# A change to a kernel

A Trainium2 kernel in raw Bass. Each change is traced through the code before it is run; then its result is given, and at the end why.

## The inputs

From the reference program:

~~~python
kernel_name = 'mk_prb_d2_jaxref_r4_2d0a06'
~~~

The reference program's inputs, by name, type and shape:

~~~text
L0_attn_seq_embeddings: float32 [8, 1024, 256]
L0_attn_in_proj_w: float32 [1024, 256]
L0_attn_conv_w: float32 [512, 1, 4]
L0_attn_conv_b: float32 [512]
L0_attn_x_proj_w: float32 [96, 512]
L0_attn_dt_proj_w: float32 [512, 64]
L0_attn_dt_proj_b: float32 [512]
L0_attn_A_log: float32 [512, 16]
L0_attn_D: float32 [512]
L0_attn_out_proj_w: float32 [256, 512]
L0_attn_ffn_w1: float32 [1024, 256]
L0_attn_ffn_b1: float32 [1024]
L0_attn_ffn_w2: float32 [256, 1024]
L0_attn_ffn_b2: float32 [256]
L0_ffn_scores: float32 [1024, 8]
L0_ffn_expert_weights: float32 [1024, 2]
L0_ffn_top_experts: int32 [1024, 2]
L0_ffn_w1: float32 [256, 2048]
L0_ffn_w2: float32 [2048, 256]
L1_attn_qkv_w: float32 [256, 768]
L1_attn_qkv_b: float32 [768]
L1_attn_w1_write: float32 [256, 64]
L1_attn_w2_write: float32 [256, 64]
L1_attn_w1_read: float32 [256, 64]
L1_attn_w2_read: float32 [256, 64]
L1_attn_memv_w: float32 [256, 256]
L1_attn_memv_b: float32 [256]
L1_attn_memg_w: float32 [256, 16]
L1_attn_memg_b: float32 [16]
L1_attn_mem_scale: float32 [16]
L1_attn_out_w: float32 [256, 256]
L1_attn_out_b: float32 [256]
L1_attn_J: float32 [6, 6]
L1_attn_decays: float32 [16]
L1_ffn_W1: float32 [1024, 256]
L1_ffn_b1: float32 [1024]
L1_ffn_W2: float32 [256, 1024]
L1_ffn_b2: float32 [256]
L1_ffn_scale: float32 []
~~~

## The kernel

This version passes the check below. Parts that the changes do not touch are left out, as marked.

~~~python
from contextlib import ExitStack
import concourse.bass as bass
from concourse import mybir
F32 = mybir.dt.float32
F32R = mybir.dt.float32r
BF16 = mybir.dt.bfloat16
ALU = mybir.AluOpType
ACT = mybir.ActivationFunctionType
AX_X = mybir.AxisListType.X
P = 128
B, S, D = 8, 1024, 256
NT = S // P
KD = D // P
HALF = 512
NC = S // HALF
TC = HALF // P
DI, NS, DTR, NCONV = 512, 16, 64, 4
MI = DI // P
FF = 1024
MF = FF // P
ME = 2048 // P
H, DH, NG = 16, 16, 8
VC = 2 * (DH + 1)
VW = 64
SLOTS = 3
VP = 32
VC1 = DH + 1
NPQ = 21
FCH = 3
FR = 7 * H
# ... lines 31 to 39 left out
    at, out = 0, {}
# ... lines 41 to 47 left out
def ring_plan(units, orders=None):
    plan, owner, turn = {}, {}, {"a": {}, "v": {}}
    for name, _, drainers in units if orders is None else ():
        for who in drainers:
# ... lines 52 to 54 left out
        for who, order in orders.items():
# ... lines 56 to 58 left out
    for n, (name, banks, drainers) in enumerate(units):
        need = {"a": 0, "v": 0}
        for bank in banks:
            for who, k in owner.get(bank, {}).items():
                need[who] = max(need[who], k)
        mine = {who: turn[who][name] for who in drainers}
        for bank in banks:
            owner[bank] = mine
        assert name not in plan
        plan[name] = (banks, n + 1, need, mine)
# ... lines 69 to 88 left out
MD = MI // ND
# ... lines 90 to 93 left out
DECAY_BANKS = (2, 3, 4, 5)
SIDE_BANKS = (6, 7)
MOE_BANKS = (2, 3, 4)
W_SLOTS = 6
# ... lines 98 to 141 left out
    at, out = 0.0, []
    for i in range(NH + 2):
        at = max(at, float(i * STEPS))
        for unit in side_units(i):
# ... lines 146 to 152 left out
def put(table, at, task, end=NH * STEPS):
# ... lines 154 to 209 left out
    for unit in prelude_units() + [u for u, _, _ in SIDE]:
# ... lines 211 to 217 left out
def max_chunks():
    return [(it, ch) for it in range(NT) for ch in range(it // TC + 1)]
def exp_chunks():
    return [(jt, ch) for ch in range(NC) for jt in range(TC * (ch + 1))]
def max_width(it, ch):
# ... lines 223 to 237 stand in the diff
        width = 2 * exp_width(jt, ch)
        if at + width > RING_COLS:
            at = 0
        need = max([n // 2 + 1 for n, (a, w, _) in enumerate(plan) if n >= len(plan) - 24 and a < at + width
                    and at < a + w], default=0)
        plan.append((at, width, need))
        at += width
    return plan
EXPS_AT = exps_plan()
# ... lines 247 to 421 stand in the diff
    ctx = ExitStack()
    with ctx:
        def sb(name, shape, dt=F32, where=ctx):
            return where.enter_context(nc.sbuf_tensor(name, shape, dt))
        def sem(name):
            return ctx.enter_context(nc.semaphore(name))
# ... lines 428 to 431 left out
        def place(at, *buffers):
# ... lines 433 to 460 left out
        xm1, delta1, du1, h0, _ = place(
            par1_at, ("xm1", [P, MI, HALF]), ("delta1", [P, MI, HALF]), ("du1", [P, MI, HALF]), ("h0", [P, MF, HALF]))
        yT, _ = place(raw_at, ("yT", [P, MI, HALF]))
        moe2, moe_h, _ = place(par1_at, ("moe2", [P, ME, D]), ("moe_h", [P, 3, HALF]))
        moe1, _ = place(par1_at + 3 * MI * HALF * 4, ("moe1", [P, KD, ME * P]))
        xm, delta, du, gate = (xm0, xm1), (delta0, delta1), (du0, du1), (gate0, gate1)
# ... lines 467 to 469 left out
        (w_l1, x_row, xn1, xT, ident_b, mask_b, ln1_stats, ln1_mv, ln1_rstd, l1_at) = place(
            arena_at, ("w_l1", [P, W_COLS - L0_COLS]), ("x_row", [P, NT, D]), ("xn1", [P, NT, D]),
            ("xT", [P, 2, KD, S + 1]), ("ident_b", [P, P], BF16), ("mask_b", [P, P], BF16),
            ("ln1_stats", [P, NT, 6]), ("ln1_mv", [P, NT, 2]), ("ln1_rstd", [P, NT]))
        assert arena_at + 4 * (W_COLS - L0_COLS) <= after_scan
        def weight(name, k=None):
            a, b = W_AT[name]
            v = w_l0[:, a:b] if b <= L0_COLS else w_l1[:, a - L0_COLS:b - L0_COLS]
# ... lines 478 to 492 stand in the diff
            ("feat_r", [P, TC, NPQ * H]), ("gsum", [FR, FCH, 1 + HALF]))
        linesT, jlines, _ = place(lines_at, ("linesT", [6 * H, HALF]), ("jlines", [P, TC, H, 6]))
        square, _ = place(lines_at, ("square", [P, TC, 2 * H, 6]))
        prod = xn1[0:FR, 0:FCH * HALF // D, :].rearrange("p a d -> p (a d)").rearrange("p (c n) -> p c n", c=FCH)
        g1, g2, h_at = place(body_at, ("g1", [P, KD, FF]), ("g2", [P, MF, D]))
        h1, _ = place(h_at, ("h1", [P, MF, HALF]))
        zT, _ = place(h_at, ("zT", [P, KD, S]))
        ps = ctx.enter_context(nc.psum_tensor("ps", [P, 8, 512], F32))
# ... lines 501 to 563 left out
        ring_filled = sem("ring_filled")
        drained_a = sem("drained_a")
        drained_v = sem("drained_v")
        xn_done = sem("xn_done")
# ... lines 568 to 573 stand in the diff
        outer_done = sem("outer_done")
        lines_read = sem("lines_read")
        lines_sq = sem("lines_sq")
        lines_sqrt = sem("lines_sqrt")
# ... lines 578 to 600 left out
        def claim(plan, unit):
            banks, _, need, _ = plan[unit]
# ... lines 603 to 607 left out
        def full(eng, plan, unit):
            banks, ready, _, _ = plan[unit]
            eng.wait_ge(ring_filled, ready)
            return ps[:, banks[0]:banks[-1] + 1, :].rearrange("p b n -> p (b n)")
        def drained(eng, plan, unit, who):
            eng.wait_ge(drained_a if who == "a" else drained_v, plan[unit][3][who])
# ... lines 614 to 633 left out
        def wide(ap, middle):
# ... lines 635 to 649 left out
        def _(sp):
# ... lines 651 to 697 left out
            sp.wait_ge(x_kept, 16 * B)
            end_round(sp, 1, leader=True)
            plan = L1_PLAN
            sp.wait_ge(setup1_p, 1)
            for task in SP_ORDER:
# ... lines 703 to 721 stand in the diff
                        for who in "av":
                            drained(sp, plan, ("qk", n // 4, i, NC - 1), who)
# ... lines 724 to 730 stand in the diff
                            j = 2 * (n % 4) + half
                            for r, part in enumerate(order):
                                src = hi if part == "h" else lo
                                row = 64 * half + DH * r
                                sp.dma_start(dst[row:row + DH, slot, :].bitcast(F32),
                                             src[DH * j:DH * (j + 1), :].bitcast(F32)).then_inc(signal[slot], 16)
                elif kind == "maxima":
                    for who in "av":
                        drained(sp, plan, ("mt", n), who)
                    for row, part in ((48, neg_hi), (49, neg_lo)):
                        sp.dma_start(qs[row:128:64, n % SLOTS, :].bitcast(F32).rearrange("h (i t) -> h i t", i=NT),
                                     part.bitcast(F32)).then_inc(neg_in[n % SLOTS], 16)
                elif kind == "resid":
                    if n:
                        sp.wait_ge(out_left, 16 * (NT // 2) * n)
                    sp.dma_start(x_row[:, :, :], resid[n + 1].rearrange("(t p) d -> p t d", p=P)).then_inc(resid_in, 16)
# ... lines 747 to 754 left out
        def _(pe):
            mm, tp = nc.tensor.matmul, nc.tensor.transpose
# ... lines 757 to 762 left out
            def side(unit):
                kind, j = unit[0], unit[1]
                bank = claim(L0_PLAN, unit)
                half = slice((j % NC) * HALF, (j % NC + 1) * HALF)
# ... lines 767 to 947 left out
            def dense(unit):
# ... lines 949 to 968 left out
                elif kind == "pb":
                    t, w = unit[2], weight("tb", KD)
                    for k in range(KD):
                        mm(bank[:, 0:D], xT[:, b % 2, k, tokens(t)], w[:, k, 0:D], start=(k == 0), stop=(k == KD - 1),
                           skip_group_check=True)
# ... lines 974 to 1000 left out
                elif kind == "zt":
                    c, k = unit[2:]
                    pe.wait_ge(z_done, NG * (b + 1))
                    for tt in range(TC):
                        last = tp(bank[:, tt * P:(tt + 1) * P], z[:, b % 2, TC * c + tt, k * P:(k + 1) * P], ident)
                elif kind == "wo":
                    w = weight("out", KD)
                    drained(pe, plan, ("zt", b, 2 * unit[2] // TC, KD - 1), "a")
                    for j in range(2):
                        t = 2 * unit[2] + j
                        for k in range(KD):
# ... lines 1012 to 1036 stand in the diff
                                  stop=(m == MF - 1))
                last.then_inc(ring_filled, 1)
            for unit in PE_ORDER:
                if unit[0] in ("sm", "mt", "st", "pv", "ot"):
                    attend(unit)
# ... lines 1042 to 1045 left out
        def _(act):
            def f(out_, in_, func, **kw):
                return nc.scalar.activation(out_, in_, func, **kw)
# ... lines 1049 to 1056 left out
            def norm_tile(b, t):
                act.wait_ge(scale_done, b + 1)
                act.wait_ge(offset_done, b + 1)
                f(x_row0[:, t, :], x_row0[:, t, :], ACT.Identity, scale=ln_rstd[:, t:t + 1],
                  bias=ln_shift[:, t:t + 1]).then_inc(norm_done, 1)
# ... lines 1062 to 1152 left out
            banks = len(DECAY_BANKS)
            for k in range(NH * STEPS):
# ... lines 1155 to 1166 left out
                f(state_bank(k), delta[j % 2][:, e * MD + d, :], ACT.Exp,
                  scale=neg_a[:, (e * MD + d) * NS + n:(e * MD + d) * NS + n + 1]).then_inc(decay_done, 1)
# ... lines 1169 to 1175 left out
            for task in ACT_ORDER:
                kind, n = task[0], task[1]
                if kind == "st":
                    both = full(act, plan, task).rearrange("p (i n) -> p i n", i=2)[:, :, 0:exp_width(*task[2:])]
                    at, width, used = EXPS_AT[EXP_AT[task[1:]]]
                    if used:
                        act.wait_ge(pt_read, used)
                    f(exps[:, at:at + width].rearrange("p (i n) -> p i n", i=2), both, ACT.Exp,
                      scale=float(DH) ** -0.5).then_inc(drained_a, 1)
                elif kind == "mt":
                    bank = full(act, plan, task)
                    if n:
                        act.wait_ge(neg_in[(n - 1) % SLOTS], 32 * ((n - 1) // SLOTS + 1))
                    f(neg_hi, bank[0:2 * NT, 0:P], ACT.Copy, scale=-1.0).then_inc(drained_a, 1)
                elif kind == "turn":
                    ch = task[2]
                    act.wait_ge(pt_read, UNITS // 2 * n + (TC // 2 if ch == 0 else UNITS // 2))
                    if n and ch == 0:
                        full(act, plan, ("ot", n - 1))
                    f(oT[:, ch * HALF:(ch + 1) * HALF], ps[:, PV_BANK, :], ACT.Copy).then_inc(oT_done, 1)
# ... lines 1196 to 1201 stand in the diff
                elif kind == "qk":
                    i, c = task[2:]
                    bank = full(act, plan, task)
                    for g in range(4 * n - SLOTS, 4 * n) if n and i + c == 0 else ():
                        act.wait_ge(q_in[g % SLOTS], loads(g, True))
                        act.wait_ge(k_in[g % SLOTS], loads(g, False))
                    col = 2 * i + n % 2
                    f((q_hi, k_hi)[i][:, c * HALF:(c + 1) * HALF], bank, ACT.Identity,
                      bias=param("qkb")[:, col:col + 1]).then_inc(drained_a, 1)
# ... lines 1211 to 1245 left out
        def _(dve):
# ... lines 1247 to 1374 left out
            scale, rate = param("scale"), param("decay")[0:FR, :]
            by_head = "p (h d) -> p h d"
            def attend(e):
                kind, g = e[0], e[1]
                h = 2 * (g % NG)
                if kind == "sm":
                    it, ch = e[2:]
# ... lines 1382 to 1402 left out
            for task in DVE_ORDER:
# ... lines 1404 to 1406 left out
                elif kind == "stats":
                    dve.wait_ge(x_loaded, 16 * (b + 1))
                    for t in (2 * task[2], 2 * task[2] + 1):
                        V.bn_stats(ln1_stats[:, t, :], xn1[:, t, :]).then_inc(stats_seen, 1)
                elif kind == "spread":
# ... lines 1412 to 1415 left out
                    V.tensor_scalar(ln1_rstd[:, :], ln1_mv[:, :, 1], EPS, None, ALU.add).then_inc(ln_var, 1)
                elif kind == "inverse":
                    dve.wait_ge(ln_sqrt, b + 1)
                    link("v", V.reciprocal(ln1_rstd[:, :], ln1_rstd[:, :]))
                elif kind == "normal":
# ... lines 1421 to 1426 stand in the diff
                    drained(dve, plan, task, "a")
                    V.scalar_tensor_tensor((q_lo, k_lo)[i][:, half], bank, param("qkb")[:, col:col + 1],
                                           (q_hi, k_hi)[i][:, half].bitcast(F32), ALU.add, ALU.subtract)\
                        .then_inc(drained_v, 1)
                elif kind == "pa":
# ... lines 1432 to 1435 left out
                    V.tensor_tensor(into[:, :, 0:DH], bank[:, 0:D].rearrange(by_head, h=H),
                                    param("vb").rearrange(by_head, h=H), ALU.add).then_inc(vals_done, 1)
                    V.tensor_tensor(gate_in[:, t, :], bank[:, 448:464], param("mgb"), ALU.add).then_inc(drained_v, 1)
# ... lines 1439 to 1467 left out
                elif kind == "fw":
# ... lines 1469 to 1473 left out
                        V.tensor_copy(gsum[:, ch, 0:1], gsum[:, ch, HALF:HALF + 1]).then_inc(gsum_set, 1)
                    dve.wait_ge(gsum_set, (b * NC + c) * FCH + ch + 1)
                    V.tensor_tensor_scan(gsum[:, ch, 1:], rate.broadcast_to([FR, HALF]), bank[0:FR, :],
                                         gsum[:, ch, 0:1], ALU.mult, ALU.add).then_inc(drained_v, 1)
                elif kind == "fr":
# ... lines 1479 to 1485 stand in the diff
                        .then_inc(drained_v, 1)
                elif kind == "ms":
                    tiles = slice(TC * task[2], TC * (task[2] + 1))
                    V.tensor_tensor(mem_in[:, tiles, :],
                                    full(dve, plan, task)[:, 0:TC * H].rearrange("p (t h) -> p t h", t=TC),
                                    wide(param("mscale"), TC), ALU.mult).then_inc(drained_v, 1)
                elif kind == "gate":
                    c = task[2]
                    tiles = slice(TC * c, TC * (c + 1))
                    dve.wait_ge(sig_done, NC * b + c + 1)
                    link("v", V.tensor_scalar(mem_in[:, tiles, :], mem_in[:, tiles, :], 1.0, None, ALU.add))
                    link("v", V.scalar_tensor_tensor(mem_in[:, tiles, :], gate_in[:, tiles, :], 1.0, mem_in[:, tiles, :],
                                                     ALU.add, ALU.mult))
                    link("v", V.reciprocal(mem_in[:, tiles, :], mem_in[:, tiles, :]))
                    link("v", V.tensor_reduce(gate8[:, tiles], mem_in[:, tiles, :], AX_X, ALU.add))
                    link("v", V.tensor_scalar(gate8[:, tiles], gate8[:, tiles], 1.0 / H, None, ALU.mult))
                    for t in range(TC * c, TC * (c + 1)):
# ... lines 1503 to 1516 stand in the diff
                elif kind == "o":
                    t = TC * task[2] + task[3]
                    bank = full(dve, plan, task)
                    dve.wait_ge(biased, b + 1)
                    V.tensor_tensor(x_row[:, t, :], bank[:, 0:D], x_row[:, t, :], ALU.add).then_inc(drained_v, 1)
                elif kind == "wo":
# ... lines 1523 to 1526 left out
                    V.tensor_tensor(both, bank.rearrange("p (t d) -> p t d", t=2), both, ALU.add).then_inc(drained_v, 1)
            end_round(dve, 2)
        @block.gpsimd
        def _(pool):
            G = nc.gpsimd
            def row_task(task):
                kind, j, i = task
                if kind == "du":
# ... lines 1535 to 1538 left out
                    pair = slice(i * MD, (i + 1) * MD)
# ... lines 1540 to 1576 left out
            for task in POOL_ORDER:
                kind, n = task[0], task[1]
                if kind == "select":
                    jt, ch = task[2:]
                    width = exp_width(jt, ch)
# ... lines 1582 to 1688 left out
    resid = nc.dram_tensor("resid", (B + 1, S, D), F32, kind="Internal").ap()
# ... lines 1690 to 1692 left out
~~~

## The check

Each version is built for the chip and then run in the instruction-level simulator with its race detector on. The run must end, and the outputs must be finite and agree with the reference within bounds. A version can fail by a data race, a semaphore race, a deadlock, NaN or inf, wrong values, a read of memory that it has not written, or a refusal by the build. The simulator fills memory that was never written with NaN and refuses most reads of bytes that still belong to an earlier tile. The race detector takes semaphore waits and drains, with what follows from them, as order. Queue order serves between TensorE's matmuls and transposes, except in the row-tile case below; on another engine it does not order a compute instruction's write after an earlier compute instruction's read, whatever the distance. It also counts as data races, when nothing orders them, two engines on one PSUM bank and 32-partition quadrant, reads included; two matmuls from different row tiles of one tiling mode into one bank and quadrant; and two Pool instructions in which different Q7 cores both read or both write the same 16 partitions, the cores being counted from each operand's start partition. A wait on an engine's compute instruction covers its earlier compute instructions. Most reads of SBUF or PSUM bytes last written under another tensor's name are refused, padding included.

## Change 1, to the kernel above

~~~diff
--- before.py
+++ after.py
@@ -223,15 +223,11 @@
     return min(HALF, (it + 1) * P - ch * HALF)
 def exp_width(jt, ch):
     return min(HALF, (ch + 1) * HALF - jt * P)
-MAX_LEAD = 16
-PV_LAG = 2
 UNITS = len(exp_chunks())
 ROW = NG * UNITS
 PAIRS = B * NG
 RING_COLS = 4 * S + HALF
 EXPS = [(g, jt, ch) for g in range(PAIRS) for jt, ch in exp_chunks()]
-PE_SHARE = 1.4
-TICK = 2.5
 def exps_plan():
     plan, at = [], 0
     for _, jt, ch in EXPS:
@@ -247,175 +243,213 @@
 EXP_AT = {e: n for n, e in enumerate(EXPS)}
 def last_exp(g):
     return ("st", g, NT - 1, NC - 1)
-def attention_times():
-    out = []
-    for g in range(PAIRS):
-        for k, (it, ch) in enumerate(max_chunks()):
-            out.append((g * UNITS + k - MAX_LEAD, ("sm", g, it, ch)))
-        out.append((g * UNITS + UNITS - 1 - MAX_LEAD + 2.25, ("mt", g)))
-        for k, (jt, ch) in enumerate(exp_chunks()):
-            u = g * UNITS + k
-            out.append((u + 0.5, ("st", g, jt, ch)))
-            if jt % 2:
-                out.append((u + PV_LAG + 0.75, ("pv", g, jt, ch)))
-        out.append((g * UNITS + UNITS - 1 + PV_LAG + 3.1, ("ot", g)))
-    return out
-def dense_units():
-    out = []
-    def add(name, cost, floor, *after):
-        out.append((name, cost, floor, after))
-    for b in range(B + 1):
-        first = b * ROW
-        if b:
-            for c in range(NC):
-                for k in range(KD):
-                    add(("zt", b - 1, c, k), 0.44, first + 8.0, *((("ms", b, NC - 1), 0),) if b < B else ())
-            for i in range(NT // 2):
-                add(("wo", b - 1, i), 1.72, first + 8.0, (("zt", b - 1, NC - 1, KD - 1), 0.9))
-        if b == B:
-            break
+WIDE_BANKS = ([4, 5], [6, 7])
+DENSE_BANKS = ([0], [1], [3])
+PV_BANK = 2
+SCORES = {P: 0.26, 2 * P: 0.32, 3 * P: 0.37, HALF: 0.43}
+LENGTH = {"xt": 0.55, "qk": 1.8, "pa": 1.6, "pb": 1.35, "lt": 0.5, "jw": 0.6, "fw": 0.5, "fr": 0.5, "ms": 2.2,
+          "zt": 0.55, "wo": 1.8, "e1": 0.35, "e2": 0.7, "f1": 1.85, "o": 3.55}
+EMPTY_A = {"xt": 0.61, "qk": 0.69, "pa": 0.55, "pb": 0.24, "lt": 0.6, "jw": 0.49, "zt": 0.6, "f1": 0.69, "mt": 0.27}
+EMPTY_V = {"qk": 0.75, "pa": 0.6, "pb": 0.43, "fw": 1.42, "fr": 0.75, "ms": 0.22, "e1": 0.75, "e2": 0.75, "o": 0.42,
+           "wo": 0.68, "mt": 0.28, "ot": 1.1}
+LEAD = 16
+LAG = 3
+SPANS = {"early": (-40, -26), "late": (-28, 4), "second": (12, 20), "mlp": (16, 90), "close": (8, 16)}
+def layer1_tasks():
+    tasks, before, place = {}, {}, {}
+    def add(engine, unit, length, tick, *after, late=0.06):
+        kind = (engine, unit[0])
+        tasks[(engine,) + unit] = (length, tick, [a for a in after + (before.get(kind),) if a], late)
+        before[kind] = (engine,) + unit
+    def spread(units, first, span):
+        total, at = sum(LENGTH[u[0]] for u in units), 0.0
+        for u in units:
+            place[u] = first + span[0] + (span[1] - span[0]) * at / total
+            at += LENGTH[u[0]]
+    def dense(unit, *after, a=(), v=()):
+        kind = unit[0]
+        add("p", unit, LENGTH[kind], place[unit], *after)
+        if kind in EMPTY_A:
+            add("a", unit, EMPTY_A[kind], place[unit], ("p",) + unit, *a)
+        if kind in EMPTY_V:
+            add("v", unit, EMPTY_V[kind], place[unit], (("a" if kind == "qk" else "p"),) + unit, *v)
+    def tiles(*kind):
+        return [kind + (c, k) for c in range(NC) for k in range(KD)]
+    def project(n):
         for i in range(2):
             for c in range(NC):
-                add(("qk", 2 * b + 1, i, c), 1.72, first + 13.5)
-        for k in range(KD):
-            for c in range(NC):
-                add(("e1", b, k, c), 0.86, first + 14.0, (("ms", b, NC - 1), 2.5))
-        for m in range(MF):
-            add(("f1", b, 0, m), 1.72, first + 16.0, (("e1", b, KD - 1, NC - 1), 0.9))
-        for q in range(MF // 2):
-            add(("e2", b, q), 0.86, first + 16.0, (("e1", b, KD - 1, NC - 1), 0))
-        for c in range(NC):
-            if c:
-                for m in range(MF):
-                    add(("f1", b, c, m), 1.72, first + 16.0, (("o", b, c - 1, TC - 1), 0))
-            for tt in range(TC):
-                add(("o", b, c, tt), 3.44, first + 16.0, (("f1", b, c, MF - 1), 3.6), (("e2", b, MF // 2 - 1), 0.9))
-    return [unit for b in range(B) for unit in before_row(b)] + out
-def before_row(b):
-    first, out = b * ROW, []
-    for c in range(NC):
-        for k in range(KD):
-            out.append((("xt", b, c, k), 0.44, first - 36.0, ()))
-    for i in range(2):
-        for c in range(NC):
-            out.append((("qk", 2 * b, i, c), 1.72, first - 31.0, ((("xt", b, c, KD - 1), 0.8),)))
-    for c in range(NC):
-        last = ("pb", b, TC * (c + 1) - 1)
-        out.append((("lt", b, c), 0.44, first - 30.0, ((last, 3.6),)))
-        out.append((("jw", b, c), 0.5, first - 30.0, ((("lt", b, c), 0.8),)))
-        for ch in range(FCH):
-            out.append((("fw", b, c, ch), 0.3, first - 30.0, ((("jw", b, c), 3.8),)))
-            out.append((("fr", b, c, ch), 0.3, first - 30.0, ((("jw", b, c), 3.8),)))
-        out.append((("ms", b, c), 2.7, first - 30.0, ((("fr", b, c, FCH - 1), 1.6),)))
-    for c in range(NC):
-        for t in range(TC * c, TC * (c + 1)):
-            after = ((("xt", b, NC - 1, KD - 1), 0.8),) + (((("o", b - 1, NC - 1, TC - 1), 0),) if b else ())
-            out.append((("pa", b, t), 1.56, first - 28.0, after))
-            out.append((("pb", b, t), 1.08, first - 28.0, after))
-    return out
-def dense_times():
-    left, done, now = dense_units(), {}, -40.0
-    while left:
-        best, soonest = None, None
-        for unit in left:
-            name, cost, floor, after = unit
-            if any(one not in done for one, _ in after):
-                continue
-            ready = max([floor] + [done[one][1] + lag for one, lag in after])
-            if ready <= now:
-                best = unit
-                break
-            if soonest is None or ready < soonest:
-                soonest = ready
-        if best is None:
-            now = soonest
-            continue
-        left.remove(best)
-        done[best[0]] = (now, now + best[1] / TICK)
-        now += best[1] / PE_SHARE
-    return done
-DENSE = dense_times()
-DENSE_DRAINS = {"xt": "a", "qk": "av", "pa": "av", "pb": "av", "lt": "a", "jw": "a", "fw": "v", "fr": "v", "ms": "v",
-                "zt": "a", "wo": "v", "e1": "v", "e2": "v", "f1": "a", "o": "v"}
-def ends(*name):
-    return DENSE[name][1]
-def engine_orders():
-    pe, act, dve, pool, sp = [], [], [], [], []
-    for at, unit in attention_times():
-        kind = unit[0]
-        pe.append((at, unit))
-        if kind == "sm":
-            dve.append((at + 0.35, unit))
-        elif kind == "mt":
-            act.append((at + 0.3, unit))
-            dve.append((at + 0.6, unit))
-            sp.append((at + 0.9, ("maxima", unit[1])))
-        elif kind == "st":
-            act.append((at + 0.35, unit))
-            if unit[2] // TC == unit[3]:
-                pool.append((at + 0.8, ("select",) + unit[1:]))
-        elif kind == "pv":
-            if unit[2] == TC * (unit[3] + 1) - 1:
-                act.append((at + 0.9, ("turn", unit[1], unit[3])))
-        elif kind == "ot":
-            dve.append((at + 0.4, unit))
-            pool.append((max(at + 1.2, ends("ms", unit[1] // NG, NC - 1) + 2.4), ("join", unit[1])))
-    for g in range(PAIRS):
-        sp.append((g * UNITS - 23.0, ("stack", g)))
-    for unit, (at, end) in DENSE.items():
-        pe.append((at, unit))
-        who = DENSE_DRAINS[unit[0]]
-        if "a" in who:
-            act.append((end + 0.3, unit))
-        if "v" in who:
-            dve.append((end + (0.8 if "a" in who else 0.4), unit))
+                a = [("s", "stack", g) for g in range(max(0, 4 * n - SLOTS), 4 * n)] if i + c == 0 else []
+                dense(("qk", n, i, c), ("a", "xt", n // 2, c, KD - 1), a=a)
+        for g in range(4 * n, 4 * n + 4):
+            add("s", ("stack", g), 8.8, g * UNITS - LEAD - 8, ("v", "qk", n, 1, NC - 1),
+                ("p",) + last_exp(g - SLOTS) if g >= SLOTS else None, late=2.6)
+    def pair(g):
+        b, first = g // NG, g * UNITS
+        for n, (it, ch) in enumerate(max_chunks()):
+            unit, width = ("sm", g, it, ch), max_width(it, ch)
+            add("p", unit, SCORES[width] + (0.2 if it // TC == ch else 0), first + n - LEAD,
+                ("s", "stack", g) if n == 0 else None)
+            add("v", unit, 0.18 + width / 492, first + n - LEAD, ("p",) + unit)
+        place["mt", g] = first + UNITS - LEAD
+        add("p", ("mt", g), 0.27, place["mt", g], ("v", "sm", g, NT - 1, NC - 1))
+        add("a", ("mt", g), EMPTY_A["mt"], place["mt", g], ("p", "mt", g), ("s", "maxima", g - 1) if g else None)
+        add("v", ("mt", g), EMPTY_V["mt"], place["mt", g], ("a", "mt", g))
+        add("s", ("maxima", g), 1.2, place["mt", g], ("v", "mt", g), late=2.0)
+        for n, (jt, ch) in enumerate(exp_chunks()):
+            unit, width, tick, lag = ("st", g, jt, ch), exp_width(jt, ch), first + n, first + n + LAG
+            used = EXPS_AT[EXP_AT[unit[1:]]][2]
+            add("p", unit, SCORES[width], tick, ("s", "maxima", g))
+            add("a", unit, 0.17 + width / 602, tick, ("p",) + unit, ("p", "pv") + EXPS[2 * used - 1] if used else None)
+            last = ("a",) + unit
+            if jt // TC == ch:
+                last = ("g", "select") + unit[1:]
+                add("g", ("select",) + unit[1:], 0.41, tick, ("a",) + unit)
+            if jt % 2:
+                turned = ("a", "turn") + ((g, 0) if ch else (g - 1, NC - 1))
+                add("p", ("pv",) + unit[1:], 0.08 + (exp_width(jt - 1, ch) + width) / 1180, lag, ("a",) + unit, last,
+                    ("v", "pa", b, jt), turned if jt == 1 and g + ch else None)
+            if jt == TC * (ch + 1) - 1:
+                add("a", ("turn", g, ch), 0.6, lag, ("p", "pv") + unit[1:], ("p", "ot", g - 1) if g and not ch else None)
+        add("p", ("ot", g), 0.9, first + UNITS + LAG, ("a", "turn", g, NC - 1))
+        add("v", ("ot", g), EMPTY_V["ot"], first + UNITS + LAG, ("p", "ot", g), ("g", "join", g - 1) if g else None)
+        add("g", ("join", g), 1.35, first + UNITS + LAG, ("v", "ot", g), ("v", "gate", b, NC - 1))
     for b in range(B):
         first = b * ROW
-        sp.append((first - 62.0, ("fetch", b)))
+        spread(tiles("xt", b) + [("qk", 2 * b, i, c) for i in range(2) for c in range(NC)], first, SPANS["early"])
+        spread([u for c in range(NC) for u in
+                [(kind, b, t) for t in range(TC * c, TC * (c + 1)) for kind in ("pa", "pb")] + [("lt", b, c), ("jw", b, c)]
+                + [(kind, b, c, ch) for ch in range(FCH) for kind in ("fw", "fr")] + [("ms", b, c)]],
+               first, SPANS["late"])
+        spread([("qk", 2 * b + 1, i, c) for i in range(2) for c in range(NC)], first, SPANS["second"])
+        spread([(kind, b, r) for kind in ("e1", "e2") for r in range(4)]
+               + [u for c in range(NC) for u in [("f1", b, c, m) for m in range(MF)] + [("o", b, c, t) for t in range(TC)]],
+               first, SPANS["mlp"])
+        spread(tiles("zt", b) + [("wo", b, i) for i in range(NT // 2)], first + ROW, SPANS["close"])
+    for b in range(B):
+        start = place["xt", b, 0, 0]
+        add("s", ("fetch", b), 0.6, start - 20, ("p", "ms", b - 1, NC - 1) if b else None, late=6.0)
         for i in range(NT // 2):
-            dve.append((first - 53.0 + i, ("stats", b, i)))
-            dve.append((first - 47.0 + i, ("normal", b, i)))
-        dve.append((first - 49.0, ("spread", b)))
-        act.append((first - 48.6, ("deviation", b)))
-        dve.append((first - 48.2, ("inverse", b)))
-        sp.append((first - 42.0, ("rows", b)))
-        for t in range(NT):
-            end = ends("pb", b, t)
-            pool.append((end + 0.8, ("outer", b, t)))
-            dve.append((end + 1.5, ("lines", b, t)))
+            add("v", ("stats", b, i), 0.9, start - 18, ("s", "fetch", b))
+        add("v", ("spread", b), 1.5, start - 14, ("v", "stats", b, NT // 2 - 1))
+        add("a", ("deviation", b), 2.8, start - 13, ("v", "spread", b))
+        add("v", ("inverse", b), 0.25, start - 12, ("a", "deviation", b))
+        for i in range(NT // 2):
+            add("v", ("normal", b, i), 0.9, start - 11, ("v", "inverse", b))
+        add("a", ("split", b), 0.33, start - 10, ("v", "normal", b, 0), ("s", "rows", b - 1, 1) if b else None)
+        add("v", ("split", b), 0.33, start - 9, ("a", "split", b))
+        for i in range(2):
+            add("s", ("rows", b, i), 3.8, start - 8, ("v", "split", b), ("p", "e2", b - 1, 3) if b else None,
+                late=3.0)
+        for c, k in [u[2:] for u in tiles("xt", b)]:
+            dense(("xt", b, c, k), ("v", "normal", b, 2 * c + 1), ("p", "f1", b - 2, NC - 1, MF - 1) if b > 1 else None)
+        project(2 * b)
+        project(2 * b + 1)
         for c in range(NC):
-            end = ends("pb", b, TC * (c + 1) - 1)
-            dve.append((end + 1.7, ("square", b, c)))
-            act.append((end + 2.1, ("length", b, c)))
-            dve.append((end + 2.5, ("unit", b, c)))
-            pool.append((end + 3.2, ("feat_r", b, c)))
-            pool.append((ends("jw", b, c) + 0.8, ("feat_w", b, c)))
-            end = ends("ms", b, c)
-            act.append((end + 0.8, ("logistic", b, c)))
-            dve.append((end + 1.2, ("gate", b, c)))
-            act.append((ends("f1", b, c, MF - 1) + 0.7, ("gelu", b, c)))
+            for t in range(TC * c, TC * (c + 1)):
+                n = NT * b + t
+                dense(("pa", b, t), ("a", "xt", b, NC - 1, KD - 1), ("p", "o", b - 1, NC - 1, TC - 1) if b else None,
+                      ("v", "gate", b - 1, NC - 1) if b else None, ("p", "zt", b - 2, NC - 1, KD - 1) if b > 1 else None,
+                      a=[("g", "outer", (n - TC) // NT, (n - TC) % NT)] if n >= TC else [])
+                dense(("pb", b, t), ("p", "pa", b, t))
+                add("g", ("outer", b, t), 1.1, place["pb", b, t], ("a", "pb", b, t),
+                    ("v", "lines", (n - 2) // NT, (n - 2) % NT) if n >= 2 else None)
+                add("v", ("lines", b, t), 1.1, place["pb", b, t], ("g", "outer", b, t))
+            at, n = place["lt", b, c], NC * b + c - 1
+            add("v", ("square", b, c), 1.92, at, ("v", "lines", b, TC * c + TC - 1),
+                ("g", "feat_w", n // NC, n % NC) if n >= 0 else None)
+            add("a", ("length", b, c), 2.9, at, ("v", "square", b, c))
+            add("v", ("unit", b, c), 2.65, at, ("a", "length", b, c))
+            dense(("lt", b, c), ("v", "unit", b, c))
+            dense(("jw", b, c), ("a", "lt", b, c))
+            free = ("p", "fr", b, c - 1, FCH - 1) if c else None
+            add("g", ("feat_r", b, c), 4.4, at, ("v", "unit", b, c), free)
+            add("g", ("feat_w", b, c), 4.4, at, ("a", "jw", b, c), free)
+            for ch in range(FCH):
+                dense(("fw", b, c, ch), ("g", "feat_w", b, c))
+                dense(("fr", b, c, ch), ("g", "feat_r", b, c), ("p", "fw", b, c, ch),
+                      v=[("v", "fw", b, c, ch), ("v", "split", b)] + ([("p", "ms", b, c - 1)] if c else []))
+            dense(("ms", b, c), ("v", "fr", b, c, FCH - 1))
+            add("a", ("logistic", b, c), 0.5, place["ms", b, c], ("v", "ms", b, c))
+            add("v", ("gate", b, c), 2.9, place["ms", b, c], ("a", "logistic", b, c), ("v", "pb", b, TC * c + TC - 1))
+        for kind in ("e1", "e2"):
+            for r in range(4):
+                dense((kind, b, r), ("s", "rows", b, 1), ("p", "ms", b, NC - 1))
+        at = place["e1", b, 0]
+        add("s", ("resid", b), 0.6, at - 10, ("s", "store", b - 1, NT // 2 - 1) if b else None, late=5.0)
+        add("v", ("bias", b), 2.3, at, ("s", "resid", b))
+        for c in range(NC):
+            for m in range(MF):
+                dense(("f1", b, c, m), ("v", "e1", b, 3), ("p", "o", b, 0, TC - 1) if c else
+                      ("p", "wo", b - 1, NT // 2 - 1) if b else None)
+            add("a", ("gelu", b, c), 6.2, place["o", b, c, 0] - 1, ("a", "f1", b, c, MF - 1))
+            for t in range(TC):
+                dense(("o", b, c, t), ("a", "gelu", b, c), ("v", "e2", b, 3), v=[("v", "bias", b)])
+        for c, k in [u[2:] for u in tiles("zt", b)]:
+            dense(("zt", b, c, k), ("g", "join", NG * b + NG - 1), ("p", "o", b, NC - 1, TC - 1),
+                  ("p", "ms", b + 1, NC - 1) if b + 1 < B else None)
         for i in range(NT // 2):
-            sp.append((ends("wo", b, i) + 1.0, ("store", b, i)))
-        loaded = ends("wo", b - 1, NT // 2 - 1) + 1.5 if b else -12.0
-        sp.append((loaded, ("resid", b)))
-        dve.append((loaded + 3.0, ("bias", b)))
-        assert loaded + 3.0 < ends("o", b, 0, 0)
-    return [[unit for _, unit in sorted(one, key=lambda x: x[0])] for one in (pe, act, dve, pool, sp)]
-PE_ORDER, ACT_ORDER, DVE_ORDER, POOL_ORDER, SP_ORDER = engine_orders()
-WIDE_BANKS = [[4, 5], [6, 7]]
-DENSE_BANKS = (0, 1, 3)
-PV_BANK = 2
+            dense(("wo", b, i), ("a", "zt", b, i // 2, KD - 1), v=[("v", "o", b, i // 2, i % 2 * 2 + 1)])
+            add("s", ("store", b, i), 0.6, place["wo", b, i], ("v", "wo", b, i), late=3.0)
+    for g in range(PAIRS):
+        pair(g)
+    return tasks
+def layer1_orders():
+    tasks = layer1_tasks()
+    pools = {"wide": [[0.0, banks] for banks in WIDE_BANKS], "dense": [[0.0, banks] for banks in DENSE_BANKS]}
+    missing, followers, ready, empties, needs = {}, {name: [] for name in tasks}, {}, {}, {}
+    for name in tasks:
+        if name[0] == "p" and name[1] != "pv":
+            empties[name[1:]] = [who for who in "av" if (who,) + name[1:] in tasks]
+            mine = [name] + [(who,) + name[1:] for who in "av"]
+            needs[name] = {a for who in empties[name[1:]] for a in tasks[(who,) + name[1:]][2] if a not in mine}
+            needs[name] -= set(tasks[name][2])
+    for name, (_, _, after, _) in tasks.items():
+        all_of = set(after) | needs.get(name, set())
+        missing[name], ready[name] = len(all_of), 0.0
+        for a in all_of:
+            followers[a].append(name)
+    open_tasks = {e: {n for n in tasks if n[0] == e and not missing[n]} for e in "pavgs"}
+    free, orders, banks, held = {e: 0.0 for e in "pavgs"}, {e: [] for e in "pavgs"}, {}, {}
+    for _ in tasks:
+        best = None
+        for e in "pavgs":
+            for name in open_tasks[e]:
+                start = max(ready[name], free[e])
+                if name in needs:
+                    start = max(start, min(at for at, _ in pools["wide" if name[1] in ("sm", "st", "ot") else "dense"]))
+                choice = (start, tasks[name][1], name)
+                if best is None or choice[:2] < best[:2]:
+                    best = choice
+        start, _, name = best
+        length, _, _, late = tasks[name]
+        end, e, unit = start + length, name[0], name[1:]
+        open_tasks[e].discard(name)
+        free[e] = end
+        orders[e].append(unit)
+        if name in needs:
+            held[unit] = min(pools["wide" if unit[0] in ("sm", "st", "ot") else "dense"], key=lambda pool: pool[0])
+            held[unit][0] = float("inf")
+            banks[unit] = held[unit][1]
+        elif e in "av" and unit in held:
+            empties[unit].remove(e)
+            if not empties[unit]:
+                held.pop(unit)[0] = end + 0.06
+        for one in followers[name]:
+            felt = end + (late if one[0] != e or e == "s" else 0.0)
+            ready[one] = max(ready[one], felt - (tasks[one][0] if name in needs.get(one, ()) else 0.0))
+            missing[one] -= 1
+            if not missing[one]:
+                open_tasks[one[0]].add(one)
+    return orders, banks, max(free.values())
+L1_ORDERS, L1_BANKS, L1_END = layer1_orders()
+PE_ORDER, ACT_ORDER, DVE_ORDER, POOL_ORDER, SP_ORDER = [L1_ORDERS[e] for e in "pavgs"]
 def layer1_units():
-    who = {"sm": "v", "st": "a", "ot": "v", "mt": "av"}
-    out, wide, dense = [], 0, 0
+    out = []
     for unit in PE_ORDER:
-        if unit[0] in ("sm", "st", "ot"):
-            out.append((unit, WIDE_BANKS[wide % len(WIDE_BANKS)], who[unit[0]]))
-            wide += 1
-        elif unit[0] != "pv":
-            out.append((unit, [DENSE_BANKS[dense % len(DENSE_BANKS)]], who.get(unit[0]) or DENSE_DRAINS[unit[0]]))
-            dense += 1
+        if unit in L1_BANKS:
+            out.append((unit, L1_BANKS[unit], "".join(who for who, order in (("a", ACT_SET), ("v", DVE_SET)) if unit in order)))
     return out
+ACT_SET, DVE_SET = set(ACT_ORDER), set(DVE_ORDER)
 L0_PLAN = ring_plan(layer0_units())
 L1_PLAN = ring_plan(layer1_units(), {"a": ACT_ORDER, "v": DVE_ORDER})
 def build(nc, x_in, w_in, p_in, moe1_in, moe2_in, resid, out):
@@ -478,15 +512,14 @@
             return v if k is None else v.rearrange("p (k n) -> p k n", k=k)
         (vals, z, rows, rden, total, smax, smax2, gate_in, mem_in, gate8, qs, ks, q_hi, q_lo, k_hi, k_lo, exps, oT,
          body_at) = place(
-            l1_at, ("vals", [P, 2, NT * H * VC1 + VP - VC1]), ("z", [P, 2, NT, D]), ("rows", [P, S + 2 * D], F32R),
+            l1_at, ("vals", [P, 2, NT * H * VC1 + VP - VC1]), ("z", [P, 2, NT, D]), ("rows", [P, 5, D], F32R),
             ("rden", [P, NT, 2]), ("total", [P, NT, 2, VC1]), ("smax", [P, H, NT]),
             ("smax2", [P, 2, NT - TC, NC]), ("gate_in", [P, NT, H]), ("mem_in", [P, NT, H]), ("gate8", [P, NT]),
             ("qs", [P, SLOTS, S], F32R), ("ks", [P, SLOTS, S], F32R), ("q_hi", [P, S], F32R), ("q_lo", [P, S], F32R),
             ("k_hi", [P, S], F32R), ("k_lo", [P, S], F32R), ("exps", [P, RING_COLS]), ("oT", [P, S]))
-        even, odd, odd_hi = (rows[0:8, 0:S].bitcast(F32), rows[0:8, S:S + D].bitcast(F32),
-                             rows[0:8, S + D:].bitcast(F32))
-        neg_hi, neg_lo = rows[32:32 + 2 * NT, 0:P], rows[32:32 + 2 * NT, P:2 * P]
-        zero_rows = rows[64:66, 0:S]
+        split_hi, split_lo = rows[0:2 * NT + 2, 0, :], rows[96:98 + 2 * NT, 0, :]
+        neg_hi, neg_lo = rows[32:32 + 2 * NT, 0, 0:P], rows[32:32 + 2 * NT, 0, P:]
+        zero_rows = rows[80:82, 0, :]
         pt1, pt2, outer, lines, norm, feat_w, feat_r, gsum, lines_at = place(
             body_at, ("pt1", [P, TC, 2 * 4 * H]), ("pt2", [P, TC, 2 * 4 * H]), ("outer", [P, 2, 2 * H, 4, 4]),
             ("lines", [P, 2, TC, 2 * H, 6]), ("norm", [P, TC * 2 * H]), ("feat_w", [P, TC, NPQ * H]),
@@ -568,6 +601,7 @@
         ln_var = sem("ln_var")
         ln_sqrt = sem("ln_sqrt")
         resid_in = sem("resid_in")
+        split_done = sem("split_done")
         h_read = sem("h_read")
         acc_read = sem("acc_read")
         rows_in = sem("rows_in")
@@ -703,19 +737,21 @@
                 kind, n = task[0], task[1]
                 if kind == "fetch":
                     if n:
-                        sp.wait_ge(rows_in, 160 * n)
+                        sp.wait_ge(split_done, 2 * n)
                         full(sp, plan, ("ms", n - 1, NC - 1))
                     sp.dma_start(xn1[:, :, :], resid[n + 1].rearrange("(t p) d -> p t d", p=P)).then_inc(x_loaded, 16)
                 elif kind == "rows":
-                    sp.wait_ge(xn_done, NT * n + 1)
+                    sp.wait_ge(split_done, 2 * (n + 1))
                     if n:
-                        full(sp, plan, ("e2", n - 1, MF // 2 - 1))
-                        full(sp, plan, ("e1", n - 1, KD - 1, NC - 1))
-                    for r in range(8):
-                        sp.dma_start(even[r:r + 1, (r % 4) * D:(r % 4 + 1) * D], xn1[1 + 2 * r:2 + 2 * r, 0, :])\
+                        full(sp, plan, ("e2", n - 1, 3))
+                        full(sp, plan, ("e1", n - 1, 3))
+                    i = task[2]
+                    for r, part in enumerate((split_hi, split_lo, split_hi)):
+                        sp.dma_start(rows[r:128:32, 1 + i, :].bitcast(F32), part[1 + 8 * i:9 + 8 * i:2, :].bitcast(F32))\
                           .then_inc(rows_in, 16)
-                    sp.dma_start(odd, xn1[2:18:2, 0, :]).then_inc(rows_in, 16)
-                    sp.dma_start(odd_hi[4:8, :], xn1[10:18:2, 0, :]).then_inc(rows_in, 16)
+                    for r, part in enumerate((split_hi, split_hi, split_lo)):
+                        sp.dma_start(rows[r:128:32, 3 + i, :].bitcast(F32), part[2 + 8 * i:10 + 8 * i:2, :].bitcast(F32))\
+                          .then_inc(rows_in, 16)
                 elif kind == "stack":
                     slot = n % SLOTS
                     for i in range(2):
@@ -724,7 +760,8 @@
                     if n >= SLOTS:
                         full(sp, plan, last_exp(n - SLOTS))
                         for row in (48, 112):
-                            sp.dma_start(qs[row:row + 2, slot, :].bitcast(F32), zero_rows.bitcast(F32))\
+                            sp.dma_start(qs[row:row + 2, slot, :].bitcast(F32).rearrange("p (i d) -> p i d", d=D),
+                                         zero_rows.bitcast(F32).unsqueeze(1).broadcast_to([2, S // D, D]))\
                               .then_inc(q_in[slot], 16)
                     for half in range(2):
                         for hi, lo, dst, signal, order in ((q_hi, q_lo, qs, q_in, "hhl"), (k_hi, k_lo, ks, k_in, "hlh")):
@@ -1012,25 +1049,25 @@
                             last = mm(bank[:, j * D:(j + 1) * D], zT[:, k, t * P:(t + 1) * P], w[:, k, :],
                                       start=(j == 0 and k == 0), stop=(j == 1 and k == KD - 1), skip_group_check=True)
                 elif kind == "e1":
-                    k, c = unit[2:]
-                    pe.wait_ge(rows_in, 160 * (b + 1))
-                    last = mm(bank, odd[0:4, k * P:(k + 1) * P], even[0:4, c * HALF:(c + 1) * HALF],
-                              start=True, stop=True)
+                    pe.wait_ge(rows_in, 192 * (b + 1))
+                    part = slice(32 * unit[2], 32 * unit[2] + 3)
+                    for k in range(KD):
+                        last = mm(bank[:, k * D:(k + 1) * D], rows[part, 3, k * P:(k + 1) * P], rows[part, 1, :],
+                                  start=True, stop=True, skip_group_check=True)
                 elif kind == "e2":
-                    q = unit[2]
-                    by_c = even.rearrange("e (r i c) -> e c r i", r=4, c=4)
-                    for j in range(2):
-                        last = mm(bank[:, j * D:(j + 1) * D].rearrange("p (r i) -> p r i", r=4),
-                                  odd_hi[:, j * P:(j + 1) * P], by_c[:, q], start=True, stop=True)
+                    part = slice(32 * unit[2], 32 * unit[2] + 3)
+                    for m in range(MF):
+                        last = mm(bank[:, m * 64:(m + 1) * 64], rows[part, 4, m % 2 * P:(m % 2 + 1) * P],
+                                  rows[part, 2, m // 2::4], start=True, stop=True, skip_group_check=True)
                 elif kind == "f1":
                     c, m = unit[2:]
-                    drained(pe, plan, ("e1", b, KD - 1, NC - 1), "v")
+                    drained(pe, plan, ("e1", b, 3), "v")
                     for k in range(KD):
                         last = mm(bank, g1[:, k, m * P:(m + 1) * P], xT[:, b % 2, k, tokens(TC * c, HALF)],
                                   start=(k == 0), stop=(k == KD - 1))
                 elif kind == "o":
                     c, tt = unit[2:]
-                    drained(pe, plan, ("e2", b, MF // 2 - 1), "v")
+                    drained(pe, plan, ("e2", b, 3), "v")
                     pe.wait_ge(gelu1_done, NC * b + c + 1)
                     for m in range(MF):
                         last = mm(bank[:, 0:D], h1[:, m, tt * P:(tt + 1) * P], g2[:, m, :], start=(m == 0),
@@ -1196,6 +1233,11 @@
                 elif kind == "deviation":
                     act.wait_ge(ln_var, n + 1)
                     f(ln1_rstd[:, :], ln1_rstd[:, :], ACT.Sqrt).then_inc(ln_sqrt, 1)
+                elif kind == "split":
+                    act.wait_ge(xn_done, NT * n + 1)
+                    if n:
+                        act.wait_ge(rows_in, 192 * n)
+                    f(split_hi, xn1[0:2 * NT + 2, 0, :], ACT.Copy).then_inc(split_done, 1)
                 elif kind == "xt":
                     c, k = task[2:]
                     f(xT[:, n % 2, k, tokens(TC * c, HALF)], full(act, plan, task), ACT.Copy).then_inc(drained_a, 1)
@@ -1421,6 +1463,10 @@
                     for t in (2 * task[2], 2 * task[2] + 1):
                         V.tensor_scalar(xn1[:, t, :], xn1[:, t, :], ln1_mv[:, t, 0:1], ln1_rstd[:, t:t + 1],
                                         ALU.subtract, ALU.mult).then_inc(xn_done, 1)
+                elif kind == "split":
+                    dve.wait_ge(split_done, 2 * b + 1)
+                    V.scalar_tensor_tensor(split_lo, xn1[0:2 * NT + 2, 0, :], 1.0, split_hi.bitcast(F32), ALU.mult,
+                                           ALU.subtract).then_inc(split_done, 1)
                 elif kind == "qk":
                     i, c = task[2:]
                     bank, half, col = full(dve, plan, task), slice(c * HALF, (c + 1) * HALF), 2 * i + b % 2
@@ -1479,7 +1525,6 @@
                     c, ch = task[2:]
                     bank = full(dve, plan, task)
                     drained(dve, plan, ("fw", b, c, ch), "v")
-                    dve.wait_ge(rows_in, 160 * (b + 1))
                     if c:
                         full(dve, plan, ("ms", b, c - 1))
                     V.scalar_tensor_tensor(prod[:, ch, :], gsum[:, ch, 0:HALF], rate, bank[0:FR, :], ALU.mult, ALU.mult)\
@@ -1503,14 +1548,13 @@
                         last = V.tensor_scalar(z[:, b % 2, t, :], z[:, b % 2, t, :], gate8[:, t:t + 1], None, ALU.mult)
                     last.then_inc(gates_read, 1)
                 elif kind == "e1":
-                    k, c = task[2:]
-                    half = slice(c * HALF, (c + 1) * HALF)
-                    V.scalar_tensor_tensor(g1[:, k, half], full(dve, plan, task), scale, weight("g1", KD)[:, k, half],
-                                           ALU.mult, ALU.add).then_inc(drained_v, 1)
+                    at = slice(task[2] * D, (task[2] + 1) * D)
+                    V.scalar_tensor_tensor(g1[:, :, at], full(dve, plan, task).rearrange("p (k n) -> p k n", k=KD), scale,
+                                           weight("g1", KD)[:, :, at], ALU.mult, ALU.add).then_inc(drained_v, 1)
                 elif kind == "e2":
-                    q = slice(2 * task[2], 2 * task[2] + 2)
-                    V.scalar_tensor_tensor(g2[:, q, :], full(dve, plan, task).rearrange("p (k n) -> p k n", k=2), scale,
-                                           weight("g2", MF)[:, q, :], ALU.mult, ALU.add).then_inc(drained_v, 1)
+                    at = slice(task[2] * D // 4, (task[2] + 1) * D // 4)
+                    V.scalar_tensor_tensor(g2[:, :, at], full(dve, plan, task).rearrange("p (m n) -> p m n", m=MF), scale,
+                                           weight("g2", MF)[:, :, at], ALU.mult, ALU.add).then_inc(drained_v, 1)
                 elif kind == "bias":
                     dve.wait_ge(resid_in, 16 * (b + 1))
                     V.tensor_tensor(x_row[:, :, :], x_row[:, :, :], wide(param("outb"), NT), ALU.add).then_inc(biased, 1)
~~~

### Trace

1. Hunks in order.
- Constants: the `MAX_LEAD` and `PE_SHARE` groups go.
- Scheduler: `layer1_tasks` and `layer1_orders` replace the timed lists. They give five engine orders and one bank set per unit.
- `layer1_units`: takes banks from `L1_BANKS`, drainers from order membership.
- `rows`: [P, S+2D] becomes [P, 5, D]. `split_hi` is partitions 0..17, `split_lo` 96..113, `neg_hi`/`neg_lo` 32..47, `zero_rows` 80..81, all in slot 0.
- New semaphore `split_done`.
- SP: `fetch` waits on `split_done`; `rows` has two tasks of six DMAs; the zero DMA becomes a broadcast.
- PE: `e1`/`e2` take K=3 operands at partition 32r.
- ACT and DVE: new `split` tasks; DVE `fr` loses its `rows_in` wait; `e1`/`e2` drains are re-sliced.

2. Does `rows` stay inside its space? It was 1536 columns and is 5*256 = 1280, so `place` needs 1024 bytes less. `neg_lo` is `rows[32:48, 0, P:]`, 128 columns, as before. In slot 0 the partitions 0..17, 32..47, 80..81 and 96..113 are disjoint. The DMA writes go to slots 1..4 only. No overlap.

3. Do the row DMAs pick the right tokens? i=0: `part[1:9:2]` is tokens 1,3,5,7 into slot 1, and `part[2:10:2]` is 2,4,6,8 into slot 3. i=1: 9..15 into slot 2, 10..16 into slot 4. The highest is 16 of 18. `rows[r:128:32]` with r=2 is 2, 34, 66, 98: four partitions against four.

4. Is the `e1` product the old one? Before, `even[r]` held token 1+2r in block r%4, so columns r*256.. of g1 got token(2+2r)[k] * token(1+2r)[n]. Now unit r multiplies slot 3 (hi, hi, lo) by slot 1 (hi, lo, hi): hi·hi + hi·lo + lo·hi. Only lo·lo is dropped. The drain writes `g1[:, :, r*256:(r+1)*256]`, with k from `(k n)`. Same result.

5. `e2`: old unit q, half j, gave g2 row 2q+j, columns r*64+i, from the moving element 4i+q. New m = 2q+j uses `m // 2::4` and `m % 2 * P`. For m=7: start 3, step 4, 64 elements, stationary columns 128..255. The drain slice for r=3 is 192..256, and 8*64 = 512 fills one bank.

6. Several `start=True` matmuls fall in one bank. By the PSUM page of the Trainium skill, a first matmul clears bits over the bank and keeps data; each group here is one matmul, so nothing accumulates afterwards. That is safe.

7. Row tiles: unit r runs at row 32r. Could r=0 and r=3 meet in one bank? Inside a unit all matmuls share `part`. Another unit gets that bank only through `claim`, whose `need` comes from `owner[bank]`, a DVE drain count; that drain follows `full`, hence the first matmul. Starts 0/32/64/96 are the positions that the skill's TensorE page names.

8. `split_done` counts. b=0: ACT increments to 1, DVE waits for 1 and increments to 2, SP waits for 2. b=1: ACT waits `rows_in` 192, reachable only after SP saw 2; then 3, DVE waits 3, gives 4. b=7: 15, then 16. No foreign increment meets a wait. `rows_in`: 2 tasks * 6 * 16 = 192 per round, and PE waits `192 * (b + 1)`, the full total.

9. Overwrite of `split_hi` at b=1: ACT waits `rows_in` 192, so the DMA reads are over. `split_lo`: DVE waits for ACT's increment, which follows that wait. Slots 1..4: SP waits `full` on e2 and e1 unit 3 of the previous round, both the last of their kind through the `before` chain. Ordered.

10. Reads of xn1 by the splits: ACT waits `NT * n + 1`, tile 0 normalised. DVE's read of its own earlier write is covered by the wait on ACT. DVE operands: both SBUF inputs start at partition 0 and the output at 96, so the two-input quadrant hazard does not arise.

11. The removed `rows_in` wait in `fr` guarded `prod`, which aliases xn1. SP no longer reads xn1; the splits do. ACT's read is ended by DVE's `split_done` wait, given that `("v", "split", b)` is a predecessor of `fr`. DVE's own read needs more than queue order: `fr` does `drained(... "fw" ...)`, a wait on a DVE instruction. Is split before `fw`? Its tick is start-9, right after normal, while `fw` follows xt, pa, lines, unit and feat_w. The previous `rows` that it needs sits a round earlier, so split comes before `fw` and the wait covers it.

12. `fetch` for n: `split_done >= 2n` covers both readers, and `full(ms n-1)` covers `prod`. The dropped `rows_in` guarded DMA reads of xn1 that no longer exist.

13. Can the new orders deadlock? `layer1_orders` emits a topological order over the declared predecessors. A PE unit is issued only after its drainers' other predecessors (`needs`) and with a free bank pool, so drains cannot be blocked by something later. Waits checked against it:
- qk on stacks 4n-3..4n-1: declared.
- st on `pt_read`: `EXPS[2 * used - 1]` is the used-th pv.
- turn(g,0) on ot(g-1), mt on maxima(g-1), stack on last_exp(g-3): declared.
- resid on the last store, `o` on bias, gelu and e2(3): declared.

14. Is there a cycle between rounds? pa(b+1) needs o(b), which needs f1(b), then wo(b-1), then zt(b-1), then join of round b-1 and ms(b). No edge returns to round b+1. At b=0 and b=7 the conditionals drop missing names.

15. Aliases: g1/g2 over the feature buffers. e1 follows ms(b); pa(b+1) follows the last o(b). zT over h1 and features: zt(b) follows o(b) and ms(b+1); f1(b+1,0) follows wo(b). Every PE edge is felt by ACT and DVE through `full`.

16. `zero_rows` moved to partition 80. The line that zeroes it is left out, as is any partition limit on that writer. The old `odd_hi[0:4]`, read by K=8 matmuls and not written by any printed DMA, points to a clear of the whole buffer, but this is not shown. The waits of pv on `vals_done`, and of outer and lines, are left out as well. The broadcast itself, [2,4,256] onto [2,4,256], moves 1024 elements and keeps the `q_in` count.

17. Weighing: no printed line gives a fault. The riskiest new access is DVE's write of `prod` over the xn1 rows read by split, closed by the `split_done` wait and the `drained` wait on `fw`. The remaining doubt is the unseen clear of `zero_rows` and unseen waits missing from the declared edges, which would be a deadlock. The forecast is a pass.

Verdict before the run: it passes the check (chance of passing: 73 in 100).

### Result

The version passed the check.

## Why change 1 passed

A near version failed with a data race:

~~~text
PsumBankConflict: PSUM bank conflict (core 0): PE WRITE(ps) and the earlier PE WRITE(ps) both use PSUM bank 0, partitions 0-31, and nothing orders them: the earlier instruction is PE instruction #6907 and engine PE is only synchronized with PE instructions through #6884. PSUM collision: two Tensor Engine matmuls from different row tiles (stationary operands at SBUF partitions 0 and 32, tiling mode 32x128) write the same PSUM bank quadrant (partitions 0-127 and 0-127) without ordering. The PE array runs different row tiles of one tiling mode concurrently; on trn2 this is NRT error 1004 (PSUM_COLLISION) at 4 or more fp32 columns per matmul and silently wrong sums at 1-2 columns.
[cut]
~~~

From that version to this one (the hunks that bear on the fault; 4 others are left out):

~~~diff
--- before.py
+++ after.py
@@ -372,19 +372,17 @@
             add("a", ("logistic", b, c), 0.5, place["ms", b, c], ("v", "ms", b, c))
             add("v", ("gate", b, c), 2.9, place["ms", b, c], ("a", "logistic", b, c), ("v", "pb", b, TC * c + TC - 1))
-        for k in range(KD):
-            for c in range(NC):
-                dense(("e1", b, k, c), ("s", "rows", b, 1), ("p", "ms", b, NC - 1))
-        for q in range(MF // 2):
-            dense(("e2", b, q), ("s", "rows", b, 1), ("p", "ms", b, NC - 1))
-        at = place["e1", b, 0, 0]
+        for kind in ("e1", "e2"):
+            for r in range(4):
+                dense((kind, b, r), ("s", "rows", b, 1), ("p", "ms", b, NC - 1))
+        at = place["e1", b, 0]
         add("s", ("resid", b), 0.6, at - 10, ("s", "store", b - 1, NT // 2 - 1) if b else None, late=5.0)
         add("v", ("bias", b), 2.3, at, ("s", "resid", b))
         for c in range(NC):
             for m in range(MF):
-                dense(("f1", b, c, m), ("v", "e1", b, KD - 1, NC - 1), ("p", "o", b, 0, TC - 1) if c else
+                dense(("f1", b, c, m), ("v", "e1", b, 3), ("p", "o", b, 0, TC - 1) if c else
                       ("p", "wo", b - 1, NT // 2 - 1) if b else None)
             add("a", ("gelu", b, c), 6.2, place["o", b, c, 0] - 1, ("a", "f1", b, c, MF - 1))
             for t in range(TC):
-                dense(("o", b, c, t), ("a", "gelu", b, c), ("v", "e2", b, MF // 2 - 1), v=[("v", "bias", b)])
+                dense(("o", b, c, t), ("a", "gelu", b, c), ("v", "e2", b, 3), v=[("v", "bias", b)])
         for c, k in [u[2:] for u in tiles("zt", b)]:
             dense(("zt", b, c, k), ("g", "join", NG * b + NG - 1), ("p", "o", b, NC - 1, TC - 1),
@@ -1052,20 +1050,17 @@
                                       start=(j == 0 and k == 0), stop=(j == 1 and k == KD - 1), skip_group_check=True)
                 elif kind == "e1":
-                    k, c = unit[2:]
                     pe.wait_ge(rows_in, 192 * (b + 1))
-                    for r in range(2):
-                        part = slice(32 * (2 * c + r), 32 * (2 * c + r) + 3)
-                        last = mm(bank[:, r * D:(r + 1) * D], rows[part, 3, k * P:(k + 1) * P], rows[part, 1, :],
+                    part = slice(32 * unit[2], 32 * unit[2] + 3)
+                    for k in range(KD):
+                        last = mm(bank[:, k * D:(k + 1) * D], rows[part, 3, k * P:(k + 1) * P], rows[part, 1, :],
                                   start=True, stop=True, skip_group_check=True)
                 elif kind == "e2":
-                    q = unit[2]
-                    for j in range(2):
-                        for r in range(4):
-                            part, at = slice(32 * r, 32 * r + 3), j * D + r * D // 4
-                            last = mm(bank[:, at:at + D // 4], rows[part, 4, j * P:(j + 1) * P], rows[part, 2, q::4],
-                                      start=True, stop=True, skip_group_check=True)
+                    part = slice(32 * unit[2], 32 * unit[2] + 3)
+                    for m in range(MF):
+                        last = mm(bank[:, m * 64:(m + 1) * 64], rows[part, 4, m % 2 * P:(m % 2 + 1) * P],
+                                  rows[part, 2, m // 2::4], start=True, stop=True, skip_group_check=True)
                 elif kind == "f1":
                     c, m = unit[2:]
-                    drained(pe, plan, ("e1", b, KD - 1, NC - 1), "v")
+                    drained(pe, plan, ("e1", b, 3), "v")
                     for k in range(KD):
                         last = mm(bank, g1[:, k, m * P:(m + 1) * P], xT[:, b % 2, k, tokens(TC * c, HALF)],
@@ -1554,12 +1549,11 @@
                     last.then_inc(gates_read, 1)
                 elif kind == "e1":
-                    k, c = task[2:]
-                    half = slice(c * HALF, (c + 1) * HALF)
-                    V.scalar_tensor_tensor(g1[:, k, half], full(dve, plan, task), scale, weight("g1", KD)[:, k, half],
-                                           ALU.mult, ALU.add).then_inc(drained_v, 1)
+                    at = slice(task[2] * D, (task[2] + 1) * D)
+                    V.scalar_tensor_tensor(g1[:, :, at], full(dve, plan, task).rearrange("p (k n) -> p k n", k=KD), scale,
+                                           weight("g1", KD)[:, :, at], ALU.mult, ALU.add).then_inc(drained_v, 1)
                 elif kind == "e2":
-                    q = slice(2 * task[2], 2 * task[2] + 2)
-                    V.scalar_tensor_tensor(g2[:, q, :], full(dve, plan, task).rearrange("p (k n) -> p k n", k=2), scale,
-                                           weight("g2", MF)[:, q, :], ALU.mult, ALU.add).then_inc(drained_v, 1)
+                    at = slice(task[2] * D // 4, (task[2] + 1) * D // 4)
+                    V.scalar_tensor_tensor(g2[:, :, at], full(dve, plan, task).rearrange("p (m n) -> p m n", m=MF), scale,
+                                           weight("g2", MF)[:, :, at], ALU.mult, ALU.add).then_inc(drained_v, 1)
                 elif kind == "bias":
                     dve.wait_ge(resid_in, 16 * (b + 1))
~~~

The easiest place to break was `e1`/`e2` on the PE. Each product now has K=3 and its operands start at partition 0, 32, 64 or 96, so each start selects a row tile. The message and the Trainium skill's PSUM page agree on the rule: two matmuls from different row tiles of one tiling mode may not write one bank and quadrant unordered. Disjoint columns do not help, and PE queue order does not serve there.

The near version's `e1` looped `for r in range(2)` with `part = slice(32 * (2 * c + r), ...)`. Starts 0 and 32 (c=0) therefore wrote the two halves of one `bank` with nothing between them. Its `e2` ran `for r in range(4)` likewise. The message names bank 0, stationary operands at partitions 0 and 32, and mode 32x128. The pair is likely `e1`'s; `e2`'s r=0 and r=1 would fit as well. At 256 or 64 columns the skill's measurement gives error 1004.

This version sets `part = slice(32 * unit[2], 32 * unit[2] + 3)` once per unit, and the inner loop runs over `k` or `m`. One unit therefore holds one row tile. The next tile gets that bank only after a drain: `need` in `ring_plan` takes the previous owner's counts, and that drain waited on `ring_filled`. The drains follow the new layout: `g1[:, :, at]` and `g2[:, :, at]`.

The trace in hindsight. The forecast was right. Step 7 decided it: "Inside a unit all matmuls share `part`". Step 17 ranked the `prod` write as riskier than this.

Step 16 is false in "moves 1024 elements": [2,4,256] holds 2048, which is 1024 per partition.

Step 11 rests on a guess about the greedy schedule. Ticks place `split` before `fw`, but of those two only `fr` declares ("v", "split", b); the SP `rows` tasks declare it too, which does not order `fw`. Step 7 leans on the left-out body of `claim`. Step 16 leaves open who zeroes `zero_rows`, and the waits of `pv`, `outer` and `lines`. The pass settles these for the run in the simulator, and is no proof for a chip.

To carry over. When a change places small-K matmul operands at partitions 0, 32, 64 and 96, check that all matmuls of one tiling mode sent to one PSUM bank and quadrant with no wait or drain ordering them use the same row tile, even where their columns are disjoint.
